# A change to a kernel

A Trainium2 kernel in raw Bass. Each change is traced through the code before it is run; then its result is given, and at the end why.

## The kernel

This version passes the check below. Parts that the changes do not touch are left out, as marked.

~~~python
from contextlib import ExitStack
import concourse.bass as bass
from concourse import mybir
ALU = mybir.AluOpType
ACT = mybir.ActivationFunctionType
F32 = mybir.dt.float32
F16 = mybir.dt.float16
BF16 = mybir.dt.bfloat16
I32 = mybir.dt.int32
AX_X = mybir.AxisListType.X
P = 128
EPS = 1e-5
def gnn_layer(nc, x, src, dst, edge_vec, edge_feat_t, w_skip0, w_skip1, w_nl0, w_nl1,
              w_fc1, w_fc2, w_out_s, w_out_v, out):
    N, F = x.shape
    S = w_skip0.shape[0]
    V = w_skip1.shape[0]
    SG = w_skip0.shape[1]
    W = w_fc2.shape[1]
    Z = SG + 3 * V
    assert (S, V, F, SG, W) == (64, 32, 160, 96, 224)
    ET, NT = src.shape
# ... lines 23 to 29 stand in the diff
    LAST_P = (N - (NM - 1) * MN) // G
# ... lines 31 to 37 stand in the diff
    TS = 256
    messages = nc.dram_tensor("messages", (1 + ET * NT, MW), F32).ap()
    with ExitStack() as ctx:
        def sb(name, shape, dt=F32):
            return ctx.enter_context(nc.sbuf_tensor(name, shape, dt))
# ... lines 43 to 77 stand in the diff
        wnl_a = sb("wnl_a", [P, S + 2 * V])
        wnl_z = sb("wnl_z", [P, 4 * V])
        wfc1 = sb("wfc1", [2 * EF, 2 * EF])
        wfc2 = sb("wfc2", [2 * EF, W])
# ... lines 82 to 94 stand in the diff
        zeros_w = sb("zeros_w", [ET, P])
        row0 = sb("row0", [1, MW])
        U = 4
# ... lines 98 to 130 left out
        macro_base = sb("macro_base", [ET, 1])
        iota_key = sb("iota_key", [ET, MN])
# ... lines 133 to 140 stand in the diff
        ob = sb("ob", [P, U, G, F])
        s_in = sem("s_in")
        s_pad = sem("s_pad")
        s_w = sem("s_w")
        s_clr = sem("s_clr")
        s_const = sem("s_const")
        s_gp_steps = sem("s_gp_steps")
        s_dve_steps = sem("s_dve_steps")
        s_tab = sem("s_tab")
# ... lines 150 to 152 left out
        s_held = sem("s_held")
        b_hot = sem("b_hot")
        b_pre = sem("b_pre")
# ... lines 156 to 162 stand in the diff
        b_rows_sb = sem("b_rows_sb")
        b_most = sem("b_most")
        b_fin = sem("b_fin")
# ... lines 166 to 193 left out
        class Nodes:
            def __init__(self, name):
# ... lines 196 to 202 left out
                self.norm = sem(f"{name}_norm")
                self.norm_d = sem(f"{name}_norm_d")
# ... lines 205 to 212 stand in the diff
                self.res = sem(f"{name}_res")
                self.st = [sem(f"{name}_st{u}") for u in range(U)]
# ... lines 215 to 238 left out
        def wait(eng, s, value):
            if not (isinstance(value, int) and value <= 0):
                eng.wait_ge(s, value)
        def earlier(q, b, depth, per):
            return q // depth * per if isinstance(q, int) else (q - b) * (per // depth)
# ... lines 244 to 250 stand in the diff
            round_b(NT // BR - 1)
        def tile_exists(t):
            return not isinstance(t, int) or 0 <= t < NT
        def groups(eng, body):
# ... lines 255 to 268 left out
        def macros(eng, body):
# ... lines 270 to 275 left out
            for i in range(U + U * full, NM):
                body(i, i % U)
        def macro_exists(i):
            return not isinstance(i, int) or 0 <= i < NM
        with ExitStack() as psum_ctx:
            def ps(name, shape, dt=F32):
# ... lines 282 to 289 stand in the diff
            p_w = bank[1][0:ET, :].rearrange("p (t c) -> p t c", c=TS)[:, :, 0:W]
            p_x = bank[2][0:ET, :].rearrange("p (t c) -> p t c", c=TS)[:, :, 0:F]
            p_xs = p_x[:, :, 0:S]
            p_xv = p_x[:, :, S:F].rearrange("p t (i k) -> p t i k", i=3)
            p_m = bank[3][0:ET, 0:2 * (V + Z)].rearrange("p (t c) -> p t c", c=V + Z)
# ... lines 295 to 297 left out
            q_z = [bank[2 + h][:, :].rearrange("p (t c) -> p t c", c=TS) for h in range(2)]
            block = psum_ctx.enter_context(nc.Block())
            @block.sync
            def _(sp):
                sp.dma_start(src_i[:], src).then_inc(s_in, 16)
                sp.dma_start(vec[:], edge_vec).then_inc(s_in, 16)
                sp.wait_ge(s_pad, 1)
                sp.dma_start(dst_i[0:ET, :], dst).then_inc(s_in, 16)
                sp.wait_ge(s_clr, 1)
# ... lines 307 to 364 left out
                sp.wait_ge(b_fin, 1)
# ... lines 366 to 368 left out
            def _(pool):
                pool.memset(dst_i[:], 0).then_inc(s_pad, 1)
                pool.memset(neg_half[:], -0.5).then_inc(s_const, 1)
                pool.memset(ident[:], 0.0).then_inc(s_gp_steps, 1)
# ... lines 373 to 379 stand in the diff
                pool.affine_select(out=tri_before[:], in_=tri_before[:], compare_op=ALU.is_ge, fill=1.0, base=0,
                                   pattern=[[-1, ET]], channel_multiplier=1).then_inc(s_const, 1)
                pool.affine_select(out=tri_rest[:], in_=tri_rest[:], compare_op=ALU.is_gt, fill=1.0, base=0,
                                   pattern=[[1, ET]], channel_multiplier=-1).then_inc(s_const, 1)
                def gathers(q, b):
                    wait(pool, e_norm, q - D + 1)
                    pool.wait_ge(e_idx, q + 1)
                    pool.sem_inc(s_held, 1)
                    for t in range(GE):
                        pool.indirect_dma_start(xg[:, b, t, :], None, x[:, :],
                                                bass.IndirectOffsetOnAxis(ap=dst_g[:, b, t:t + 1], axis=0)
                                                ).then_inc(e_x[b], 16)
                def scales(q, b):
                    pool.wait_ge(e_var, q + 1)
# ... lines 394 to 408 stand in the diff
                    if within(q + 3):
                        gathers(q + 3, (b + 3) % D)
                    if within(q + 2):
                        scales(q + 2, (b + 2) % D)
                    if within(q - 1):
# ... lines 414 to 419 left out
                        pool.tensor_tensor(cr_a[:, :, 2, :], w4xv[:, :, 0, :],
                                           h[:, :, 1:2].to_broadcast((ET, GE, V)), ALU.mult).then_inc(e_gp, 1)
# ... lines 422 to 450 left out
                pool.wait_ge(b_fin, 1)
# ... lines 452 to 455 left out
                pool.wait_ge(b_fin, 1)
                with pool.If(pool.value_load(most_i[0:1, 0:1]) > CAP):
                    pool.iota(iota_i[:], pattern=[[1, 4], [G, P]], base=0, channel_multiplier=0).then_inc(r_iota, 1)
                    nodes(redo, True)
            @block.vector
            def _(dve):
                steps = [0]
                def link(ins):
                    steps[0] += 1
                    ins.then_inc(s_dve_steps, 1)
                    dve.wait_ge(s_dve_steps, steps[0])
                for t in (wfc1, wo_v, wo_u, wsk_a, wsk_z, wnl_a, wnl_z, row0, zeros_w):
# ... lines 468 to 498 stand in the diff
                    last.then_inc(chain, 1)
                    dve.wait_ge(chain, base + 1)
                    dve.tensor_tensor(sums[:, 0, :], stat[:, :, 1], stat[:, :, 4], ALU.subtract)
                    dve.tensor_tensor(sums[:, 1, :], stat[:, :, 2], stat[:, :, 5], ALU.add)
                    dve.tensor_tensor(sums[:, 2, :], stat[:, :, 1], stat[:, :, 4], ALU.add).then_inc(chain, 1)
                    if meanwhile[0]:
                        meanwhile[0]()
                    dve.wait_ge(chain, base + 2)
                    dve.tensor_tensor(sums[:, 3, :], sums[:, 0, :], sums[:, 0, :], ALU.mult)
                    dve.tensor_scalar(sums[:, 1, :], sums[:, 1, :], 1.0 / F, EPS, ALU.mult, ALU.add).then_inc(chain, 1)
                    if meanwhile[1]:
                        meanwhile[1]()
                    dve.wait_ge(chain, base + 3)
                    dve.scalar_tensor_tensor(out=sums[:, 4, :], in0=sums[:, 3, :], scalar=0.25,
                                             in1=sums[:, 1, :], op0=ALU.mult, op1=ALU.add).then_inc(done, 1)
                def shift(bias, sums, rstd):
                    return dve.scalar_tensor_tensor(out=bias, in0=sums[:, 2, :], scalar=-0.5, in1=rstd,
                                                    op0=ALU.mult, op1=ALU.mult)
                def shift_e(q, b):
                    dve.wait_ge(e_pw, q + 1)
                    shift(e_bias[:, b, :], e_sum[:, b, :, :], e_rstd[:, b, :]).then_inc(e_ln, 1)
                def stats_e(q, b):
# ... lines 521 to 553 stand in the diff
                    h = hat[:, bass.ds(p * GE, GE), :]
                    dve.wait_ge(e_wsb, p + 1)
# ... lines 556 to 559 left out
                    dve.tensor_tensor(w4xv[:], w[:, :, W - V:W].unsqueeze(2).to_broadcast((ET, GE, 3, V)),
                                      p_xv, ALU.mult).then_inc(e_w4xv, 1)
                    dve.tensor_tensor(xvh[:], h3.to_broadcast((ET, GE, 3, V)), p_xv, ALU.mult).then_inc(e_dot, 1)
# ... lines 563 to 566 left out
                    dve.tensor_tensor(parts[:, :, :, 0:V],
                                      w[:, :, 2 * S:2 * S + V].unsqueeze(2).to_broadcast((ET, GE, 3, V)),
                                      p_xv, ALU.mult).then_inc(e_px, 1)
                    dve.wait_ge(e_dot, 3 * p + 1)
                    dve.tensor_tensor(dot[:, 0, :, :], xvh[:, :, 0, :], xvh[:, :, 1, :], ALU.add).then_inc(e_dot, 1)
# ... lines 572 to 584 left out
                def complete(p, c):
# ... lines 586 to 593 left out
                    dve.tensor_copy(msg[:, c, :, LOCAL:NODE + 1], place_of[:, bass.ds(p * GE, GE), :]).then_inc(e_fix, 1)
# ... lines 595 to 607 left out
                def nodes(n, every, parts=(OPEN, ROUNDS)):
                    def stats_n(i, u, meanwhile=(None, None)):
                        dve.wait_ge(n.x[u], earlier(i, u, U, 16) + 16)
                        wait(dve, n.norm, 2 * (i - U) + 2)
# ... lines 612 to 625 stand in the diff
                            wait(dve, n.st[u], earlier(i, u, U, 16))
                        dve.wait_ge(n.sg, 2 * i + h + 1)
                        z = q_z[h]
                        o = ob[:, u, 4 * h:4 * h + 4, :]
                        dve.tensor_tensor(o[:, :, 0:S], z[:, :, 0:S], sg[:, h, :, 0:S], ALU.mult)
                        dve.tensor_tensor(o[:, :, S:F].rearrange("p t (i k) -> p t i k", i=3),
                                          z[:, :, SG:Z].rearrange("p t (i k) -> p t i k", i=3),
                                          sg[:, h, :, S:SG].unsqueeze(2).to_broadcast((P, 4, 3, V)),
                                          ALU.mult).then_inc(n.mul, 1)
                    def residual(i, u):
                        dve.wait_ge(n.mul, 2 * i + 2)
                        dve.tensor_tensor(ob[:, u, :, :], ob[:, u, :, :], xb[:, u, :, :], ALU.add).then_inc(n.res, 1)
                    def places(i):
                        def chunk(k, b):
                            c = i * NC + k
                            dve.wait_ge(r_m[b], (c + (2 if b == 0 else 1)) // 2 * 16 if isinstance(c, int)
# ... lines 642 to 656 left out
                    def norm_last(i, u):
                        wait(dve, n.t, 2 * (i - 2) + 2)
                        dve.wait_ge(n.ln, i + 1)
                        for g in (3, 7):
                            dve.tensor_scalar(nn[:, u % 2, g // 4, :, 3], xb[:, u, g, :], n_rstd[:, u, g:g + 1],
                                              n_bias[:, u, g:g + 1], ALU.mult, ALU.add).then_inc(n.norm_d, 1)
# ... lines 663 to 671 left out
                    def round_n(i, u):
# ... lines 673 to 676 left out
                            norm_last(i + 1, (u + 1) % U)
# ... lines 678 to 684 stand in the diff
                            stats_n(i + 2, (u + 2) % U, hots)
                        else:
                            for h in hots:
# ... lines 688 to 709 left out
                for j in range(2):
                    same, cross = slice(2 * V * j, 2 * V * j + V), slice(2 * V * j + V, 2 * V * j + 2 * V)
                    dve.tensor_scalar(wo_v[same, :], wo_v[same, :], 1.0 / 32.0, None, ALU.mult)
                    last = dve.tensor_scalar(wo_v[cross, :], wo_v[cross, :], 1.5 ** 0.5 / 32.0, None, ALU.mult)
# ... lines 714 to 716 left out
                dve.wait_ge(b_fin, 1)
# ... lines 718 to 725 left out
            def _(act):
                act.wait_ge(s_tab, 1)
                act.activation(vec_r[:], vec_d2[:], ACT.Sqrt).then_inc(s_sqrt, 1)
                def norm_e(q, b, tiles):
                    act.wait_ge(e_ln, q + 1)
                    wait(act, e_t, q - 1)
                    for t in tiles:
                        last = act.activation(hn[:, b % 2, :, t], xg[0:ET, b, t, :], ACT.Relu,
# ... lines 734 to 757 stand in the diff
                        p = q - 2
                        if within(p):
                            act.wait_ge(e_tt, GE * p + t + 1)
                            wait(act, e_m, GE * p + t - 1)
                            act.activation(tpt[:, t % 2, :], p_tt, ACT.Copy).then_inc(e_ttsb, 1)
                    def put(p, c, j):
                        if within(p):
                            act.wait_ge(e_m, GE * p + 2 * j + 2)
                            if j == 0:
                                wait(act, e_st[c], earlier(p, c, 2, 16))
                            act.activation(msg[:, c, 2 * j:2 * j + 2, :], p_m, ACT.Copy).then_inc(e_msb, 1)
                    if within(q):
# ... lines 770 to 772 left out
                        act.activation(hz[:, c, :], p_tz, ACT.Copy).then_inc(e_ht, 1)
# ... lines 774 to 787 left out
                    if within(q):
                        act.wait_ge(e_w, q + 1)
                        wait(act, e_tp, q - 1)
                        act.activation(w_sb[:, c, :, :], p_w, ACT.Copy).then_inc(e_wsb, 1)
                    if isinstance(q, int) and q == NG + 1:
                        nodes(main, False, (OPEN,))
                def nodes(n, every, parts=(OPEN, ROUNDS)):
                    def norm(i, u, h):
                        act.wait_ge(n.ln, i + 1)
                        wait(act, n.t, 2 * (i - 2) + h + 1)
                        for g in range(4 * h, 4 * h + 3):
                            last = act.activation(nn[:, u % 2, h, :, g % 4], xb[:, u, g, :], ACT.Relu,
                                                  bias=n_bias[:, u, g:g + 1], scale=n_rstd[:, u, g:g + 1])
                        last.then_inc(n.norm, 1)
                    def evacuate(i, h):
                        act.wait_ge(n.t, 2 * i + h + 1)
# ... lines 804 to 819 stand in the diff
                        act.activation(sg[:, h, :, :], q_z[h][:, :, 0:SG], ACT.Sigmoid).then_inc(n.sg, 1)
                    def rows_of(i, u):
                        wait(act, n.g[u], earlier(i, u, U, 64))
                        act.activation(slot_m[:, u, :], slots_i[:, bass.ds(i * BPM, BPM)], ACT.Copy).then_inc(n.idx, 1)
                    if OPEN in parts:
                        norm(0, 0, 0)
                        norm(0, 0, 1)
                        if not every:
                            act.wait_ge(b_fin, 1)
                            for i in range(U):
                                rows_of(i, i)
# ... lines 831 to 851 stand in the diff
                            rows_of(i + 4, u)
# ... lines 853 to 856 left out
                act.wait_ge(b_fin, 1)
                with act.If(act.value_load(most_i[0:1, 0:1]) > CAP):
                    nodes(redo, True)
# ... lines 860 to 897 stand in the diff
                pe.wait_ge(s_w, 16 * len(weight_loads))
                idt = ident[0:ET, 0:ET]
                TURN = (0, SG, SG + P)
# ... lines 901 to 908 left out
                def round_e(q, b):
                    p, c = q - 2, b % 2
                    def turn(t, p=p, c=c):
# ... lines 912 to 916 left out
                        for i in range(3):
                            last = pe.transpose(p_tt[:, i * ET:(i + 1) * ET], tp[:, c, t, TURN[i]:TURN[i] + P], idt)
                        last.then_inc(e_tt, 1)
                    def project(t):
# ... lines 921 to 928 left out
                        pe.matmul(p_m[:, t % 2, 0:SG], a[0:SG, 0:ET], wo_s[:], start=(t % 2 == 0), stop=True,
                                  skip_group_check=True)
                        pe.matmul(p_m[:, t % 2, SG:SG + 2 * V], a[:, ET:2 * ET], wo_v[:], start=False, stop=True,
                                  skip_group_check=True)
                        last = pe.matmul(p_m[:, t % 2, SG + 2 * V:Z + V], a[:, 2 * ET:3 * ET], wo_u[:],
                                         start=False, stop=True, skip_group_check=True)
                        last.then_inc(e_m, 1)
                    def weights(tiles):
# ... lines 937 to 941 left out
                        for t in tiles:
                            part = slice(EF * (t // 2), EF * (t // 2) + EF)
                            last = pe.matmul(p_w[:, t, :], hid[part, t % 2 * ET:(t % 2 + 1) * ET], wfc2[part, :],
# ... lines 945 to 963 left out
                    if within(q):
                        wait(pe, e_px, q)
                        for t in range(GE):
                            pe.matmul(p_x[:, t, 0:P], ht[:, c, t * ET:(t + 1) * ET], wnl_a[:],
                                      start=(t % 2 == 0), stop=True, skip_group_check=True)
                            if t % 2 == 1:
                                j = t // 2
                                last = pe.matmul(p_x[:, 2 * j:2 * j + 2, P:F], hz[:, c, :],
# ... lines 972 to 976 left out
                def nodes(n, every):
# ... lines 978 to 984 left out
                    def skip(i, h):
# ... lines 986 to 988 left out
                        for t in range(4):
                            pe.matmul(z[:, t, 0:F], nt_a[:, h, t * P:(t + 1) * P], wsk_a[:], start=(t % 2 == 0),
                                      stop=False, skip_group_check=True)
                            if t % 2 == 1:
                                j = t // 2
                                pe.matmul(z[:, 2 * j:2 * j + 2, F:Z], nt_z[:, h, :],
# ... lines 995 to 1008 stand in the diff
                            for t in range(RC):
                                pe.wait_ge(n.hot, (i * NC + k) * RC + t + 1)
                                for g in range(G):
                                    last = pe.matmul(q_z[g // 4][:, g % 4, 0:Z], key_hot[:, t % 2, g * P:g * P + P],
                                                     again[:, b, t, 0:Z], start=False, stop=True, skip_group_check=True)
                                last.then_inc(r_used, 1)
                        chunks(pe, chunk)
                        for h in range(2):
                            pe.matmul(q_z[h][:, 0, 0:Z], zeros_w[:], again[:, 0, 0, 0:Z], start=False, stop=True,
                                      skip_group_check=True).then_inc(n.z, 1)
# ... lines 1019 to 1070 left out
~~~

## The check

Each version is built for the chip and then run in the instruction-level simulator with its race detector on. The run must end, and the outputs must be finite and agree with the reference within bounds. A version can fail by a data race, a semaphore race, a deadlock, NaN or inf, wrong values, a read of memory that it has not written, or a refusal by the build. The simulator fills memory that was never written with NaN and refuses most reads of bytes that still belong to an earlier tile.

## Change 1, to the kernel above

~~~diff
--- before.py
+++ after.py
@@ -23,7 +23,7 @@
     GE = 4
     NG = NT // GE
     EF = w_fc1.shape[0]
-    assert NT % GE == 0 and NT % 8 == 0
+    assert NT % GE == 0
     G = 8
     MN = P * G
     NM = -(-N // MN)
@@ -31,7 +31,10 @@
     assert N % G == 0
     BPM = G // 2
     NB = NM * BPM
-    CAP = P
+    CAP = P // 2
+    BR, BLOCK, BATCH = 20, 10, 5
+    W_EVEN, W_ODD, SHARE, ROUND = 2.0 ** 4, 2.0 ** -12, 2.0 ** 16, 1.5 * 2.0 ** 23
+    assert NT % BR == 0 and BR == 2 * BLOCK and BLOCK * ET < 2048 and ET * NT < 2 ** 15
     MW = 200
     LOCAL, NODE = Z, Z + 1
     TU = SG + 6 * V
@@ -43,35 +46,47 @@
         def sem(name):
             return ctx.enter_context(nc.semaphore(name))
         ident = sb("ident", [P, P])
-        tri_before = sb("tri_before", [ET, ET], BF16)
-        tri_rest = sb("tri_rest", [ET, ET], BF16)
-        ones_bf = sb("ones_bf", [ET, ET], BF16)
+        tri_before = sb("tri_before", [ET, ET], F16)
+        tri_rest = sb("tri_rest", [ET, ET], F16)
+        ones_h = sb("ones_h", [ET, ET], F16)
         iota_i = sb("iota_i", [P, 512], I32)
         iota_bin = sb("iota_bin", [P, NB], F16)
-        iota_slot = sb("iota_slot", [P, CAP], F16)
-        iota_local = sb("iota_local", [P, 2 * P])
-        zeros_bf = sb("zeros_bf", [P, NB], BF16)
+        iota_slot = sb("iota_slot", [P, P], F16)
+        iota_local = sb("iota_local", [P, P])
+        zeros_h = sb("zeros_h", [P, NB], F16)
         neg_half = sb("neg_half", [P, G])
         ones = sb("ones", [P, 1])
         src_i = sb("src_i", [ET, NT], I32)
         dst_i = sb("dst_i", [P, NT], I32)
-        row_i = sb("row_i", [ET, 1], I32)
+        row_i = sb("row_i", [ET, BLOCK], I32)
         tmp_a = sb("tmp_a", [ET, NT], I32)
         tmp_b = sb("tmp_b", [ET, NT], I32)
+        tmp_c = sb("tmp_c", [ET, NT], I32)
         bin_of = sb("bin_of", [ET, NT])
         place_of = sb("place_of", [ET, NT, 2])
-        tile_no = sb("tile_no", [ET, NT])
-        neg_tile = sb("neg_tile", [ET, NT])
-        row_no = sb("row_no", [ET, 1])
+        odd = sb("odd", [ET, NT])
+        weight = sb("weight", [ET, NT])
+        first_slot = sb("first_slot", [ET, NT])
+        rounder = sb("rounder", [ET, BATCH])
+        unit = sb("unit", [ET, NT])
+        unit_odd = sb("unit_odd", [ET, NT])
+        sign = sb("sign", [ET, NT])
+        row_no = sb("row_no", [ET, BLOCK])
+        neg_row = sb("neg_row", [ET, BLOCK])
+        part_i = sb("part_i", [P, 1], I32)
+        unit_of_slot = sb("unit_of_slot", [P, 1])
         vec = sb("vec", [ET, NT, 3])
         vec_sq = sb("vec_sq", [ET, NT, 3])
         vec_d2 = sb("vec_d2", [ET, NT])
         vec_r = sb("vec_r", [ET, NT])
         vec_n = sb("vec_n", [ET, 2, NT])
         hat = sb("hat", [ET, NT, 4])
-        slots_i = sb("slots_i", [CAP, NB], I32)
-        tab_row = sb("tab_row", [CAP, NB])
-        most = sb("most", [ET, 1])
+        slots_i = sb("slots_i", [P, NB], I32)
+        tab_row = sb("tab_row", [P, 2, NB])
+        empty = sb("empty", [P, 2, NB])
+        whole = sb("whole", [ET, NB])
+        rest = sb("rest", [ET, NB])
+        most = sb("most", [ET, 4])
         most_i = sb("most_i", [ET, 1], I32)
         wsk_a = sb("wsk_a", [P, SG + 2 * V])
         wsk_z = sb("wsk_z", [P, 4 * V])
@@ -82,13 +97,15 @@
         wo_s = sb("wo_s", [S + V, SG])
         wo_v = sb("wo_v", [P, 2 * V])
         wo_u = sb("wo_u", [P, 2 * V])
-        BR = 8
-        bin_hot = sb("bin_hot", [ET, BR, NB], BF16)
+        bin_hot = sb("bin_hot", [ET, BR, NB], F16)
         rank_junk = sb("rank_junk", [ET, 2, NB], BF16)
         rank = sb("rank", [ET, BR])
-        off_slot = sb("off_slot", [ET, GE, CAP])
-        slot_t = sb("slot_t", [ET, GE, CAP], BF16)
-        slot_r = sb("slot_r", [ET, GE, CAP], BF16)
+        both = sb("both", [ET, 2, BATCH])
+        share = sb("share", [ET, 2, BATCH])
+        evens = sb("evens", [ET, 2, BATCH])
+        slot = sb("slot", [ET, BR])
+        off_slot = sb("off_slot", [ET, 2, P])
+        slot_v = sb("slot_v", [ET, BLOCK, P], F16)
         D = 4
         msg = sb("msg", [ET, 2, GE, Z + V])
         hu = sb("hu", [ET, GE, 3, V])
@@ -133,8 +150,7 @@
         key_hot = sb("key_hot", [ET, 2, MN])
         slot_m = sb("slot_m", [P, U, BPM], I32)
         mg = sb("mg", [P, U, BPM, MW])
-        hot = sb("hot", [P, 2, BPM, 2 * P])
-        off = sb("off", [P, 2 * P])
+        hot = sb("hot", [P, 2, BPM, P])
         nt_a = sb("nt_a", [P, 2, 4 * P])
         nt_z = sb("nt_z", [P, 2, P])
         sg = sb("sg", [P, 2, 4, SG])
@@ -156,7 +172,10 @@
         b_rank = sem("b_rank")
         b_off = sem("b_off")
         b_slot = sem("b_slot")
-        b_row = sem("b_row")
+        b_split = sem("b_split")
+        b_share = sem("b_share")
+        b_dec = sem("b_dec")
+        b_empty = sem("b_empty")
         b_const = sem("b_const")
         b_tab = sem("b_tab")
         b_end = sem("b_end")
@@ -205,8 +224,6 @@
                 self.t = sem(f"{name}_t")
                 self.ht = sem(f"{name}_ht")
                 self.hot = sem(f"{name}_hot")
-                self.off = sem(f"{name}_off")
-                self.hot_a = sem(f"{name}_hot_a")
                 self.z = sem(f"{name}_z")
                 self.sg = sem(f"{name}_sg")
                 self.mul = sem(f"{name}_mul")
@@ -244,7 +261,7 @@
         def edge_tiles(eng, body):
             def round_b(q):
                 for k in range(BR):
-                    body(q * BR + k, k)
+                    body(q * BR + k, k, q)
             round_b(0)
             with eng.Fori(1, NT // BR - 1) as q:
                 round_b(q)
@@ -282,8 +299,7 @@
                 return psum_ctx.enter_context(nc.psum_tensor(name, shape, dt))
             bank = [ps(f"bank{i}", [P, 1024]) for i in range(4)]
             p_cnt = [bank[0][0:ET, 512 * j:512 * j + NB] for j in range(2)]
-            p_tile = bank[1][:, 0:NB]
-            p_row = bank[2][:, 0:NB]
+            p_tab = [bank[1][:, 0:NB], bank[2][:, 0:NB]]
             p_t = bank[0][:, 0:GE * ET]
             p_h = p_t[:, 0:2 * ET]
             p_tz = bank[0][:, 512:512 + ET]
@@ -373,7 +389,8 @@
                 pool.memset(tri_before[:], 0.0).then_inc(s_gp_steps, 1)
                 pool.memset(tri_rest[:], 0.0).then_inc(s_gp_steps, 1)
                 pool.iota(iota_i[:], pattern=[[1, 512]], base=0, channel_multiplier=0).then_inc(s_const, 1)
-                pool.iota(row_i[:], pattern=[[1, 1]], base=1, channel_multiplier=1).then_inc(s_const, 1)
+                pool.iota(row_i[:], pattern=[[ET, BLOCK]], base=1, channel_multiplier=1).then_inc(s_const, 1)
+                pool.iota(part_i[:], pattern=[[0, 1]], base=0, channel_multiplier=1).then_inc(s_const, 1)
                 pool.wait_ge(s_gp_steps, 3)
                 pool.affine_select(out=ident[:], in_=ident[:], compare_op=ALU.not_equal, fill=1.0, base=0,
                                    pattern=[[-1, P]], channel_multiplier=1).then_inc(s_const, 1)
@@ -394,15 +411,31 @@
                     pool.tensor_tensor(e_rstd[:, b, :], e_sum[:, b, 4, :], neg_half[0:ET, 0:GE], ALU.pow).then_inc(e_pw, 1)
                 gathers(0, 0)
                 gathers(1, 1)
-                def tile_b(t, k):
-                    wait(pool, b_tab, t - GE + 1)
-                    pool.wait_ge(b_rank, t + 1)
-                    pool.sem_inc(s_held, 1)
-                    pool.tensor_scalar(slot_r[:, k % GE, :], iota_slot[0:ET, :], rank[:, k:k + 1], row_no[:, 0:1],
-                                       ALU.is_equal, ALU.mult).then_inc(b_row, 1)
+                def tile_b(t, k, q):
+                    if k % BATCH == BATCH - 1:
+                        n, b, first = BR // BATCH * q + k // BATCH, k // BATCH % 2, k - BATCH + 1
+                        tiles = bass.ds(t - BATCH + 1, BATCH)
+                        ranks = rank[:, first:k + 1]
+                        pool.wait_ge(b_rank, t + 1)
+                        wait(pool, b_slot, t - BR + 1)
+                        pool.tensor_tensor(both[:, b, :], ranks, unit[:, tiles], ALU.mult).then_inc(b_split, 1)
+                        pool.tensor_tensor(share[:, b, :], ranks, unit_odd[:, tiles], ALU.mult).then_inc(b_share, 1)
+                        pool.wait_ge(b_split, 4 * n + 1)
+                        pool.tensor_tensor(evens[:, b, :], both[:, b, :], rounder[:], ALU.add).then_inc(b_split, 1)
+                        pool.wait_ge(b_share, 2 * n + 1)
+                        pool.tensor_tensor(share[:, b, :], share[:, b, :], first_slot[:, tiles], ALU.add).then_inc(b_share, 1)
+                        pool.wait_ge(b_split, 4 * n + 2)
+                        pool.tensor_tensor(evens[:, b, :], evens[:, b, :], rounder[:], ALU.subtract).then_inc(b_split, 1)
+                        pool.wait_ge(b_split, 4 * n + 3)
+                        pool.tensor_tensor(evens[:, b, :], evens[:, b, :], sign[:, tiles], ALU.mult).then_inc(b_split, 1)
+                        pool.wait_ge(b_split, 4 * n + 4)
+                        pool.wait_ge(b_share, 2 * n + 2)
+                        pool.tensor_tensor(slot[:, first:k + 1], evens[:, b, :], share[:, b, :], ALU.add).then_inc(b_dec, 1)
+                    if isinstance(t, int) and t == BLOCK:
+                        scales(0, 0)
+                    if isinstance(t, int) and t == BR - 1:
+                        scales(1, 1)
                 pool.wait_ge(b_const, 1)
-                scales(0, 0)
-                scales(1, 1)
                 edge_tiles(pool, tile_b)
                 gathers(2, 2)
                 def round_e(q, b):
@@ -468,31 +501,27 @@
                     last = dve.memset(t[:], 0.0)
                 link(last)
                 link(dve.memset(row0[:, LOCAL:LOCAL + 1], -1.0))
-                dve.memset(ones_bf[:], 1.0)
+                dve.memset(ones_h[:], 1.0)
                 dve.memset(ones[:], 1.0)
-                dve.memset(zeros_bf[:], 0.0).then_inc(s_clr, 1)
+                dve.memset(zeros_h[:], 0.0).then_inc(s_clr, 1)
                 dve.wait_ge(s_in, 48)
                 def rows_of(q, b):
                     wait(dve, e_x[b], earlier(q, b, D, 64))
                     dve.tensor_copy(dst_g[:, b, :], dst_i[:, bass.ds(q * GE, GE)]).then_inc(e_idx, 1)
                 for q in range(D):
                     rows_of(q, q)
-                dve.wait_ge(s_const, 6)
-                link(dve.tensor_tensor(vec_sq[:], vec[:], vec[:], ALU.mult))
-                link(dve.tensor_tensor(vec_d2[:], vec_sq[:, :, 0], vec_sq[:, :, 1], ALU.add))
-                dve.tensor_tensor(vec_d2[:], vec_d2[:], vec_sq[:, :, 2], ALU.add).then_inc(s_tab, 1)
+                dve.wait_ge(s_const, 7)
                 dve.tensor_copy(iota_bin[:], iota_i[:, 0:NB])
-                dve.tensor_copy(iota_slot[:], iota_i[:, 0:CAP])
-                dve.tensor_copy(iota_local[:], iota_i[:, 0:2 * P])
-                link(dve.tensor_scalar(tmp_a[:], src_i[:], 10, 2, ALU.logical_shift_right, ALU.logical_shift_left))
-                link(dve.tensor_scalar(tmp_b[:], src_i[:], 1, BPM - 1, ALU.logical_shift_right, ALU.bitwise_and))
-                link(dve.tensor_tensor(bin_of[:], tmp_a[:], tmp_b[:], ALU.add))
-                link(dve.tensor_scalar(tmp_a[:], src_i[:], 3, P - 1, ALU.logical_shift_right, ALU.bitwise_and))
-                link(dve.tensor_scalar(tmp_b[:], src_i[:], 1, 7, ALU.bitwise_and, ALU.logical_shift_left))
-                link(dve.tensor_tensor(place_of[:, :, 0], tmp_a[:], tmp_b[:], ALU.add))
-                dve.tensor_copy(place_of[:, :, 1], src_i[:])
-                dve.tensor_copy(tile_no[:], iota_i[0:ET, 0:NT])
-                link(dve.tensor_copy(row_no[:], row_i[:]))
+                dve.tensor_copy(iota_slot[:], iota_i[:, 0:P])
+                dve.tensor_copy(iota_local[:], iota_i[:, 0:P])
+                dve.tensor_scalar(tmp_a[:], src_i[:], 10, 2, ALU.logical_shift_right, ALU.logical_shift_left)
+                dve.tensor_scalar(tmp_c[:], src_i[:], 1, None, ALU.bitwise_and)
+                link(dve.tensor_scalar(tmp_b[:], src_i[:], 1, 2, ALU.logical_shift_right, ALU.bitwise_and))
+                link(dve.tensor_tensor(tmp_a[:], tmp_a[:], tmp_b[:], ALU.add))
+                dve.tensor_tensor(bin_of[:], tmp_a[:], tmp_c[:], ALU.add)
+                link(dve.tensor_scalar(tmp_b[:], src_i[:], 1, 1, ALU.logical_shift_right, ALU.bitwise_and))
+                link(dve.tensor_copy(odd[:], tmp_b[:]))
+                link(dve.tensor_scalar(weight[:], odd[:], W_ODD - W_EVEN, W_EVEN, ALU.mult, ALU.add))
                 def layer_norm(rows, stat, sums, chain, base, done, meanwhile=(None, None)):
                     for t in range(rows.shape[1]):
                         last = dve.bn_stats(stat[:, t, :], rows[:, t, :])
@@ -521,33 +550,75 @@
                     dve.wait_ge(e_x[b], earlier(q, b, D, 64) + 64)
                     wait(dve, e_norm, q - D + 1)
                     layer_norm(xg[0:ET, b, :, :], e_stat[:, b, :, :], e_sum[:, b, :, :], e_sums, 3 * q, e_var)
-                dve.memset(most[:], 0.0)
-                dve.tensor_scalar(neg_tile[:], tile_no[:], -1.0, None, ALU.mult).then_inc(b_const, 1)
+                dve.memset(empty[:, 0, :], 0.0)
+                link(dve.memset(empty[:, 1, :], 0.5))
                 def bins_of(t, k):
                     wait(dve, b_tab, t - BR + 1)
-                    dve.tensor_scalar(bin_hot[:, k, :], iota_bin[0:ET, :], bin_of[:, bass.ds(t, 1)], None,
-                                      ALU.is_equal).then_inc(b_hot, 1)
+                    dve.tensor_scalar(bin_hot[:, k, :], iota_bin[0:ET, :], bin_of[:, bass.ds(t, 1)],
+                                      weight[:, bass.ds(t, 1)], ALU.is_equal, ALU.mult).then_inc(b_hot, 1)
                 for t in range(4):
                     bins_of(t, t)
-                stats_e(0, 0)
-                stats_e(1, 1)
-                shift_e(0, 0)
-                def tile_b(t, k):
+                dve.tensor_scalar(first_slot[:], odd[:], float(CAP), None, ALU.mult)
+                dve.memset(rounder[:], ROUND)
+                dve.tensor_scalar(unit[:], odd[:], 1.0 / W_ODD / W_EVEN - W_EVEN ** -2, W_EVEN ** -2, ALU.mult, ALU.add)
+                dve.tensor_scalar(unit_odd[:], odd[:], SHARE / W_ODD / W_EVEN, None, ALU.mult)
+                dve.tensor_scalar(sign[:], odd[:], -SHARE - 1.0, 1.0, ALU.mult, ALU.add)
+                dve.tensor_copy(row_no[:], row_i[:])
+                link(dve.tensor_copy(unit_of_slot[:], part_i[:]))
+                dve.tensor_scalar(neg_row[:], row_no[:], -1.0, None, ALU.mult).then_inc(b_const, 1)
+                link(dve.tensor_scalar(unit_of_slot[:], unit_of_slot[:], float(CAP), None, ALU.is_ge))
+                link(dve.tensor_scalar(unit_of_slot[:], unit_of_slot[:], 1.0 / W_ODD - 1.0 / W_EVEN, 1.0 / W_EVEN,
+                                       ALU.mult, ALU.add))
+                link(dve.tensor_tensor(vec_sq[:], vec[:], vec[:], ALU.mult))
+                link(dve.tensor_tensor(vec_d2[:], vec_sq[:, :, 0], vec_sq[:, :, 1], ALU.add))
+                dve.tensor_tensor(vec_d2[:], vec_d2[:], vec_sq[:, :, 2], ALU.add).then_inc(s_tab, 1)
+                link(dve.tensor_scalar(tmp_a[:], src_i[:], 3, P - 1, ALU.logical_shift_right, ALU.bitwise_and))
+                dve.tensor_copy(place_of[:, :, 0], tmp_a[:])
+                dve.tensor_copy(place_of[:, :, 1], src_i[:])
+                def tile_b(t, k, q):
+                    if k % BLOCK == 3 and not (isinstance(t, int) and t < BR):
+                        m = 2 * q + k // BLOCK - 2
+                        r = k // BLOCK % 2
+                        dve.wait_ge(b_tab, t - 13)
+                        dve.scalar_tensor_tensor(out=empty[:, r, :], in0=p_tab[r], scalar=0.0, in1=empty[:, r, :],
+                                                 op0=ALU.is_equal, op1=ALU.add).then_inc(b_empty, 1)
                     wait(dve, b_rank, t - 1)
+                    wait(dve, b_dec, BR // BATCH * q + k // BATCH + 1 - BR // BATCH)
                     dve.wait_ge(b_pre, t + 1)
                     dve.tensor_tensor_reduce(out=rank_junk[:, k % 2, :], in0=bin_hot[:, k, :], in1=p_cnt[k % 2], scale=1.0,
                                              scalar=0.0, op0=ALU.mult, op1=ALU.add,
                                              accum_out=rank[:, k:k + 1]).then_inc(b_rank, 1)
                     if tile_exists(t + 4):
                         bins_of(t + 4, (k + 4) % BR)
+                    if isinstance(t, int) and t == BATCH:
+                        stats_e(0, 0)
+                    if isinstance(t, int) and t == BLOCK + BATCH:
+                        stats_e(1, 1)
+                    if isinstance(t, int) and t == BR - 1:
+                        shift_e(0, 0)
                 edge_tiles(dve, tile_b)
                 dve.wait_ge(b_end, 1)
-                dve.reduce_max(most[:], p_cnt[(NT - 1) % 2], AX_X).then_inc(b_most, 1)
-                dve.wait_ge(b_most, 1)
-                dve.tensor_copy(most_i[:], most[:])
+                total = p_cnt[(NT - 1) % 2]
+                link(dve.tensor_scalar(whole[:], total, 1.0 / W_EVEN, ROUND, ALU.mult, ALU.add))
+                link(dve.tensor_scalar(whole[:], whole[:], ROUND, None, ALU.subtract))
+                dve.reduce_max(most[:, 0:1], whole[:], AX_X)
+                link(dve.scalar_tensor_tensor(out=rest[:], in0=total, scalar=1.0 / W_EVEN, in1=whole[:],
+                                              op0=ALU.mult, op1=ALU.subtract))
+                dve.reduce_max(most[:, 1:2], rest[:], AX_X)
                 dve.wait_ge(b_rows_sb, 1)
-                dve.scalar_tensor_tensor(out=slots_i[:], in0=p_tile, scalar=float(ET), in1=tab_row[:],
-                                         op0=ALU.mult, op1=ALU.add).then_inc(b_fin, 1)
+                for r in range(2):
+                    last = dve.scalar_tensor_tensor(out=empty[:, r, :], in0=p_tab[r], scalar=0.0, in1=empty[:, r, :],
+                                                    op0=ALU.is_gt, op1=ALU.mult)
+                link(last)
+                dve.tensor_scalar(most[:, 2:3], most[:, 1:2], SHARE, None, ALU.mult)
+                for r in range(2):
+                    last = dve.scalar_tensor_tensor(out=tab_row[:, r, :], in0=empty[:, r, :], scalar=2.0 * BLOCK * ET,
+                                                    in1=tab_row[:, r, :], op0=ALU.mult, op1=ALU.add)
+                link(last)
+                dve.tensor_tensor(most[:, 3:4], most[:, 0:1], most[:, 2:3], ALU.max)
+                link(dve.tensor_tensor(empty[:, 0, :], tab_row[:, 0, :], tab_row[:, 1, :], ALU.add))
+                dve.tensor_copy(most_i[:], most[:, 3:4])
+                dve.tensor_scalar(slots_i[:], empty[:, 0, :], float(ET * NT), None, ALU.min).then_inc(b_fin, 1)
                 def products(p, c):
                     w = w_sb[:, c, :, :]
                     h3 = hat[:, bass.ds(p * GE, GE), 0:3].unsqueeze(3)
@@ -612,14 +683,14 @@
                         wait(dve, n.norm_d, 2 * (i - U) + 2)
                         layer_norm(xb[:, u, :, :], n_stat[:, u, :, :], n_sum[:, u, :, :], n.c, 3 * i, n.var,
                                    meanwhile)
-                    def hot_n(i, u, bins=range(BPM - 1)):
+                    def hot_n(i, u, bins=range(BPM)):
                         if 0 in bins:
                             dve.wait_ge(n.g[u], earlier(i, u, U, 64) + 64)
                             wait(dve, n.z, 2 * (i - 2) + 2)
                         for k in bins:
                             last = dve.tensor_scalar(hot[:, u % 2, k, :], iota_local[:], mg[:, u, k, LOCAL:LOCAL + 1],
                                                      None, ALU.is_equal)
-                        if BPM - 2 in bins:
+                        if BPM - 1 in bins:
                             last.then_inc(n.hot, 1)
                     def gate(i, u, h):
                         if h == 0:
@@ -678,7 +749,7 @@
                         if macro_exists(i - 1):
                             residual(i - 1, (u + 3) % U)
                         if macro_exists(i + 1) and not every:
-                            hots = [lambda b=b: hot_n(i + 1, (u + 1) % U, b) for b in (range(0, 2), range(2, BPM - 1))]
+                            hots = [lambda b=b: hot_n(i + 1, (u + 1) % U, b) for b in (range(0, 2), range(2, BPM))]
                         else:
                             hots = [None, None]
                         if macro_exists(i + 2):
@@ -734,24 +805,23 @@
                                               bias=e_bias[:, b, t:t + 1], scale=e_rstd[:, b, t:t + 1])
                     if GE - 1 in tiles:
                         last.then_inc(e_norm, 1)
-                norm_e(0, 0, range(GE))
                 act.wait_ge(b_const, 1)
-                def slots_of(t, k):
-                    act.activation(slot_t[:, k % GE, :], off_slot[:, k % GE, :], ACT.Relu,
-                                   bias=tile_no[:, bass.ds(t, 1)], scale=neg_tile[:, bass.ds(t, 1)]).then_inc(b_slot, 1)
-                def tile_b(t, k):
-                    wait(act, b_tab, t - GE + 1)
-                    wait(act, b_off, t)
-                    act.wait_ge(b_rank, t + 1)
-                    act.activation(off_slot[:, k % GE, :], iota_slot[0:ET, :], ACT.Abs, bias=rank[:, k:k + 1],
+                def tile_b(t, k, q):
+                    act.wait_ge(b_dec, BR // BATCH * q + k // BATCH + 1)
+                    act.activation(off_slot[:, k % 2, :], iota_slot[0:ET, :], ACT.Abs, bias=slot[:, k:k + 1],
                                    scale=-1.0).then_inc(b_off, 1)
-                    if tile_exists(t - 1):
-                        slots_of(t - 1, (k - 1) % BR)
+                    wait(act, b_tab, t - BLOCK + 1)
+                    act.wait_ge(b_off, t + 1)
+                    r = k % BLOCK
+                    act.activation(slot_v[:, r, :], off_slot[:, k % 2, :], ACT.Relu, bias=row_no[:, r:r + 1],
+                                   scale=neg_row[:, r:r + 1]).then_inc(b_slot, 1)
+                    if isinstance(t, int) and t == BR - 1:
+                        norm_e(0, 0, range(GE))
                 edge_tiles(act, tile_b)
-                act.wait_ge(b_off, NT)
-                slots_of(NT - 1, (NT - 1) % BR)
                 act.wait_ge(b_end, 1)
-                act.activation(tab_row[:], p_row, ACT.Copy).then_inc(b_rows_sb, 1)
+                for r in range(2):
+                    last = act.activation(tab_row[:, r, :], p_tab[r], ACT.Copy, scale=unit_of_slot[:, 0:1])
+                last.then_inc(b_rows_sb, 1)
                 def round_e(q, b):
                     c = b % 2
                     def take(t):
@@ -804,16 +874,6 @@
                         wait(act, n.z, 2 * i + h - 1)
                         act.activation(nt_a[:, h, :], q_t[h], ACT.Relu)
                         act.activation(nt_z[:, h, :], q_tz[h], ACT.Relu).then_inc(n.ht, 1)
-                    def distances(i, u):
-                        act.wait_ge(n.g[u], earlier(i, u, U, 64) + 64)
-                        wait(act, n.hot_a, i)
-                        act.activation(off[:], iota_local[:], ACT.Abs, bias=mg[:, u, BPM - 1, LOCAL:LOCAL + 1],
-                                       scale=-1.0).then_inc(n.off, 1)
-                    def last_hot(i, u):
-                        wait(act, n.z, 2 * (i - 2) + 2)
-                        act.wait_ge(n.off, i + 1)
-                        act.activation(hot[:, u % 2, BPM - 1, :], off[:], ACT.Relu, bias=ones[:, 0:1],
-                                       scale=-1.0).then_inc(n.hot_a, 1)
                     def sigmoids(i, h):
                         act.wait_ge(n.z, 2 * i + h + 1)
                         wait(act, n.mul, 2 * i + h - 1)
@@ -831,21 +891,14 @@
                     if ROUNDS not in parts:
                         return
                     evacuate(0, 0)
-                    if not every:
-                        distances(0, 0)
-                        last_hot(0, 0)
                     def round_n(i, u):
                         if macro_exists(i - 1):
                             sigmoids(i - 1, 1)
                         evacuate(i, 1)
                         if macro_exists(i + 1):
                             norm(i + 1, (u + 1) % U, 0)
-                            if not every:
-                                distances(i + 1, (u + 1) % U)
                         sigmoids(i, 0)
                         if macro_exists(i + 1):
-                            if not every:
-                                last_hot(i + 1, (u + 1) % U)
                             evacuate(i + 1, 0)
                             norm(i + 1, (u + 1) % U, 1)
                         if macro_exists(i + 4) and not every:
@@ -860,38 +913,37 @@
             @block.tensor
             def _(pe):
                 pe.wait_ge(b_hot, 1)
-                for o in (p_cnt[0], p_cnt[1], p_tile, p_row):
-                    pe.matmul(o, zeros_bf[0:ET, 0:o.shape[0]], zeros_bf[0:ET, :], start=True, stop=False,
+                for o in (*p_cnt, *p_tab):
+                    pe.matmul(o, zeros_h[0:ET, 0:o.shape[0]], zeros_h[0:ET, :], start=True, stop=False,
                               skip_group_check=True)
                 def count(k, tri, of):
                     return pe.matmul(p_cnt[k % 2], tri[:], bin_hot[:, of % BR, :], start=False, stop=False,
                                      skip_group_check=True)
-                def table(t, k):
+                def table(t, k, q):
+                    if k % BLOCK == 0:
+                        wait(pe, b_empty, 2 * q + k // BLOCK - 1)
                     pe.wait_ge(b_slot, t + 1)
-                    pe.wait_ge(b_row, t + 1)
-                    for o, slot in ((p_tile, slot_t), (p_row, slot_r)):
-                        last = pe.matmul(o, slot[:, k % GE, :], bin_hot[:, k, :], start=False, stop=False,
-                                         skip_group_check=True)
-                    last.then_inc(b_tab, 1)
+                    pe.matmul(p_tab[k // BLOCK % 2], slot_v[:, k % BLOCK, :], bin_hot[:, k, :], start=False, stop=False,
+                              skip_group_check=True).then_inc(b_tab, 1)
                 count(0, tri_before, 0).then_inc(b_pre, 1)
                 pe.wait_ge(b_hot, 2)
-                count(1, ones_bf, 0)
+                count(1, ones_h, 0)
                 count(1, tri_before, 1).then_inc(b_pre, 1)
-                def tile_b(t, k):
+                def tile_b(t, k, q):
                     if tile_exists(t + 2):
                         pe.wait_ge(b_hot, t + 3)
                     pe.wait_ge(b_rank, t + 1)
                     count(k, tri_rest, k)
                     if tile_exists(t + 2):
-                        count(k, ones_bf, k + 1)
+                        count(k, ones_h, k + 1)
                         count(k, tri_before, k + 2).then_inc(b_pre, 1)
-                    if tile_exists(t - 2):
-                        table(t - 2, (k - 2) % BR)
+                    if tile_exists(t - BLOCK):
+                        table(t - BLOCK, (k - BLOCK) % BR, q if k >= BLOCK else q - 1)
                 edge_tiles(pe, tile_b)
-                table(NT - 2, (NT - 2) % BR)
-                table(NT - 1, (NT - 1) % BR)
-                for o in (p_cnt[0], p_cnt[1], p_tile, p_row):
-                    last = pe.matmul(o, zeros_bf[0:ET, 0:o.shape[0]], zeros_bf[0:ET, :], start=False, stop=True,
+                for t in range(NT - BLOCK, NT):
+                    table(t, t % BR, t // BR)
+                for o in (*p_cnt, *p_tab):
+                    last = pe.matmul(o, zeros_h[0:ET, 0:o.shape[0]], zeros_h[0:ET, :], start=False, stop=True,
                                      skip_group_check=True)
                 last.then_inc(b_end, 1)
                 pe.wait_ge(b_fin, 1)
@@ -995,14 +1047,12 @@
                                           wsk_z[:, 2 * V * j:2 * V * j + 2 * V],
                                           start=False, stop=every, skip_group_check=True)
                     def add(i, u, h):
-                        if h == 0:
-                            pe.wait_ge(n.hot, i + 1)
-                        else:
-                            pe.wait_ge(n.hot_a, i + 1)
-                        for t in range(4):
-                            g = 4 * h + t
-                            last = pe.matmul(q_z[h][:, t, 0:Z], hot[:, u % 2, g // 2, (g % 2) * P:(g % 2) * P + P],
-                                             mg[:, u, g // 2, 0:Z], start=False, stop=True, skip_group_check=True)
+                        pe.wait_ge(n.hot, i + 1)
+                        for t in (0, 2, 1, 3):
+                            slots = slice(CAP * (t // 2), CAP * (t // 2) + CAP)
+                            pair = 2 * h + t % 2
+                            last = pe.matmul(q_z[h][:, t, 0:Z], hot[slots, u % 2, pair, :], mg[slots, u, pair, 0:Z],
+                                             start=False, stop=True, skip_group_check=True)
                         last.then_inc(n.z, 1)
                     def add_every(i):
                         def chunk(k, b):
~~~

### Trace

1. Hunks in order.
- The constants become CAP 64, BR 20, BLOCK 10 and BATCH 5, with W_EVEN 16, W_ODD 2^-12, SHARE 2^16 and ROUND 1.5·2^23, plus asserts on NT and ET.
- SBUF: F16 constants replace BF16 ones. New are, among others, `odd`, `weight`, `first_slot`, `rounder`, `unit`, `unit_odd`, `sign`, `neg_row`, `unit_of_slot`, `empty`, `whole`, `rest`, `both`, `share`, `evens`, `slot`, `slot_v`. `hot` is halved and `off` is gone.
- Semaphores: `b_split`, `b_share`, `b_dec`, `b_empty` come in. `b_row`, `n.off`, `n.hot_a` go out.
- PSUM: `p_tab` takes the places of `p_tile` and `p_row`, in bank[1] and bank[2].
- Pool decodes ranks in batches. DVE has new setup, empty counting and final assembly. ACT builds `slot_v` and drops the node distances. PE has one table matmul per tile, and `add` uses 64-row operands.

2. Setup on DVE. Do the increments of `s_const` reach 7? neg_half, iota_i, row_i, part_i, ident, tri_before and tri_rest make seven. `tmp_a` and `tmp_c` precede the linked `tmp_b`. The linked add into `tmp_a` precedes `bin_of`, and the next write of `tmp_b` comes after the only reader of its old value. `odd` is linked before `weight`. With odd=1, 2^-12−16+16 is exactly 2^-12, a normal fp16 value. Closed.

3. Do other engines read the new constants too early? Pool and ACT both pass `wait_ge(b_const, 1)`. The `neg_row` op that posts it follows `first_slot`, `rounder`, `unit`, `unit_odd`, `sign` and `row_no`, and the linked copy sits before it, so its read of `row_no` is safe. `unit_of_slot` is finished after that, but ACT reads it after `b_end`, which rests on `b_hot` values posted later still.

4. Arithmetic. For E earlier even and O earlier odd edges, `p_cnt` is 16E + 2^-12·O. Rank is 256E + 2^-8·O for an even edge and 2^-8·E + 2^-24·O for an odd one. Times `unit` (2^-8 or 2^8), both give E + 2^-16·O, and adding and subtracting ROUND leaves E. For odd, `share` is 2^16·E + O + 64 and `sign` is −65536, so `slot` is O+64. For even it is E. All fit in 24 bits for E under 128. `rank_junk` stays BF16, which cannot hold these values, but `accum_out` is an F32 buffer. VectorE computes in fp32; the Trainium skill does not say whether the accumulator sees values before output rounding. This remains a small risk.

5. Pool batches, n = 4q + k//5. Batch 0 waits for `b_rank` 5, split waits 1, 2, 3, 4 and share waits 1, 2, matching four and two posts. Batch 1 asks 5..8 and 3, 4. A middle batch n=6 asks 25..28. Does batch n overwrite `evens[b]` while batch n−2 reads it? Batch n−1 waited on a post issued after that read, on partitions each core owns, so it closes. `slot` reuse at t=24 asks `b_slot` 5, after ACT consumed tiles 0..4. `rank` reuse on DVE at t=20 asks `b_dec` 4+0+1−4 = 1. This closes too.

6. ACT. `off_slot[k%2]` is waited for by `b_off` t+1. Its rewrite two tiles on follows a wait on `b_off` t, posted after the earlier reader. `slot_v` row r is reused once `b_tab` reaches t−9, that is table(t−10). Row numbers reach BLOCK·ET < 2048, exact in F16. Relu(row·(1−off)) is the row at the matching slot and 0 elsewhere.

7. Tables and empties. Block 0 (tiles 0..9) goes into p_tab[0], block 1 into p_tab[1]. DVE at t=23 waits `b_tab` 10 and reads p_tab[0]. PE writes block 2 at its tile 30 behind `b_empty` 1. Block 3 asks 2. At t=33 DVE waits 20 and reads p_tab[1], while PE cannot enter block 3 before `b_empty` 2. For the last round Q, the waits ask 2Q−1 and 2Q, and DVE posts exactly 2Q in total. So no PSUM bank is read while PE writes it.

8. Deadlock question. DVE at t=23 needs table(9), issued in PE tile 19, which needs `b_rank` 20 and `b_hot` 22, both posted already. It also needs `b_slot` 10, from batch 1 at rank 10. `bins_of(t+4)` asks `b_tab` t−15, table(t−16) in PE tile t−6. ACT tile 19 asks `b_tab` 10, then norm_e asks `e_ln` 1, posted by shift_e(0) at DVE t=19. That asks `e_pw` 1 from Pool at t=10, which asks `e_var` 1 from stats_e at DVE t=5. Pool's scales(1) at t=19 asks `e_var` 2 from DVE t=15. No cycle appears.

9. End of binning. PE runs the last ten tables with k 10..19 and posts `b_end`. ACT scales p_tab by 1/16 or 4096 while DVE reads only p_cnt. DVE touches p_tab after `b_rows_sb`, so the pair of readers never shares a bank. A slot filled in block j of its parity has been counted empty j times, from 0 or 0.5, so 20·ET·empty gives 20·ET·j plus 0 or 10·ET. Adding `tab_row` gives 1 + t·ET + p, the message row. Unfilled slots are masked to 0. The other table contributes 0. Links separate each dependent step, and `most` is max(E, O). An overflow index lies between 0 and ET·NT and goes to the redo branch.

10. Nodes. With g = 4h+t, bin is 2h + (t%2) and the half is t//2, agreeing with `pair` and `slots`; local is (n>>3)&127. `n.hot` is posted only with bin 3, and both halves wait for it. Can two row tiles write one PSUM bank together? The Trainium skill's PSUM page says different row tiles must not. Stride TS=256 puts t=0,1 in the first 2 KiB and t=2,3 in the second. Rows 0–63 write only the first, rows 64–127 only the second, so order (0, 2, 1, 3) is safe. Preceding skip matmuls use 128 rows.

11. Legality and leftovers. Pool touches no PSUM. `total` is the only PSUM input of its op, and likewise `p_tab`. ACT Copy takes a [P,1] pointer scale; the ScalarE page allows pointer scales and states no exception for Copy. Row starts 0 and 64 are legal tile positions. Semaphore count falls by one. NT's value, the SBUF total, any waiter on `s_held`, and the initial `hot_n` call are in unseen lines.

12. Weighing. No fault was found. The riskiest new access is DVE's read of p_tab mid-accumulation, closed by `dve.wait_ge(b_tab, t - 13)` and `wait(pe, b_empty, 2 * q + k // BLOCK - 1)`. Residual doubt lies in the bf16 junk output and unseen shapes. The forecast is a pass.

Verdict before the run: it passes the check (chance of passing: 85 in 100).

### Result

The version passed the check. It also gave the right result on a Trainium2 chip.

## Why change 1 passed

A near version failed with a data race:

~~~text
PsumBankConflict: PSUM bank conflict (core 0): DVE READ(bank1) and the earlier Activation READ(bank1) both use PSUM bank 2, partitions 0-31, and nothing orders them: the earlier instruction is Activation instruction #406 and engine DVE is only synchronized with Activation instructions through #405.
Prior Instruction I-6843 : ACT Activation wait:S[b_end]>=1 out=[dt.float32@tab_row_set:[[784, 128], [1, 392]]] in=[dt.float32@bank1_set:[[1024, 128], [1, 392]], 0, dt.float32@unit_of_slot_set:[[1, 128], [1, 1]], 0] func=ActivationFunctionType.Copy 
[cut]
~~~

From that version to this one:

~~~diff
--- before.py
+++ after.py
@@ -606,9 +606,9 @@
                                               op0=ALU.mult, op1=ALU.subtract))
                 dve.reduce_max(most[:, 1:2], rest[:], AX_X)
+                dve.wait_ge(b_rows_sb, 1)
                 for r in range(2):
                     last = dve.scalar_tensor_tensor(out=empty[:, r, :], in0=p_tab[r], scalar=0.0, in1=empty[:, r, :],
                                                     op0=ALU.is_gt, op1=ALU.mult)
                 link(last)
-                dve.wait_ge(b_rows_sb, 1)
                 dve.tensor_scalar(most[:, 2:3], most[:, 1:2], SHARE, None, ALU.mult)
                 for r in range(2):
~~~

After `b_end`, ACT and DVE both read `p_tab`. ACT runs `act.activation(tab_row[:, r, :], p_tab[r], ACT.Copy, ...)`, and DVE later reads `in0=p_tab[r]` in the `ALU.is_gt` mask. Both are reads, so no data value depends on their order. The PSUM skill page nevertheless says that two engines on one bank and quadrant at once collide, ScalarE read against VectorE read included.

The line that keeps them apart is `dve.wait_ge(b_rows_sb, 1)` before the mask loop. ACT posts `b_rows_sb` on its last copy, so both copies are over first. The only PSUM operand of DVE's earlier tail work is `total`, which lies in `bank[0]`.

The near version had the same wait after that loop. It still covered the use of `tab_row`, but the mask was ordered only by `b_end`. The message names that pair: Activation #406, the Copy into `tab_row` from `bank1`, against a DVE read of `bank1`, PSUM bank 2, with DVE synchronized only through #405.

The mid-run reads are ordered separately: `dve.wait_ge(b_tab, t - 13)` holds DVE until a block is complete, and PE's wait on `b_empty` holds the next block of that table.

The trace in hindsight. Step 9 decided the point that the near version breaks: ACT scales `p_tab` while DVE reads only `p_cnt`, and DVE touches `p_tab` after `b_rows_sb`. Step 7 closed the other shared use, with waits of 10 and 20 on `b_tab` and 1 and 2 on `b_empty`. Step 12 named that mid-accumulation read as the riskiest, while the near run broke at the tail.

The pass, with the right chip result, settles the BF16 `rank_junk` doubt of step 4 for these inputs, and the SBUF total and pointer scale on Copy of step 11. Step 11 left NT, the `s_held` waiters and the initial `hot_n` call to unseen lines. Whether the run's inputs entered the redo branch is not shown.

To carry over. When a change has VectorE and ScalarE both read one PSUM table after its accumulation ends, check that a semaphore orders the two reads, and that the wait stands before the PSUM read and not only before the use of the SBUF copy. The PSUM skill page counts read against read in one bank and quadrant as a collision.
